# A change to a kernel

A Trainium2 kernel in raw Bass. Each change is traced through the code before it is run; then its result is given, and at the end why.

## The inputs

The reference program's inputs, by name, type and shape:

~~~text
x: float32 [128, 64, 384]
adj: float32 [128, 64, 64]
L0_gnn_W_left: float32 [2, 384, 384]
L0_gnn_W_right: float32 [2, 384, 384]
L0_gnn_W_lin: float32 [2, 384, 384]
L0_gnn_b_lin: float32 [2, 384]
L0_gnn_ln_a: float32 [2, 384]
L0_gnn_ln_b: float32 [2, 384]
L1_gnn_Wl: float32 [2, 384, 384]
L1_gnn_bl: float32 [2, 384]
L1_gnn_Ws: float32 [2, 384, 384]
L1_gnn_bs: float32 [2, 384]
L1_gnn_Wr: float32 [2, 384, 384]
L1_gnn_br: float32 [2, 384]
L1_gnn_ln_w: float32 [2, 384]
L1_gnn_ln_b: float32 [2, 384]
~~~

## The kernel

This version passes the check below. Parts that the changes do not touch are left out, as marked.

~~~python
from contextlib import ExitStack
import numpy as np
import concourse.bass as bass
from concourse import mybir
ALU = mybir.AluOpType
ACT = mybir.ActivationFunctionType
AX = mybir.AxisListType
F32 = mybir.dt.float32
F32R = mybir.dt.float32r
BF16 = mybir.dt.bfloat16
P = 128
NT = 4
TOK = NT * P
STREAMS = 2
# ... lines 15 to 20 stand in the diff
    c = np.zeros((P, C_ALL), np.float32)
    j, i = np.arange(P)[:, None], np.arange(P)[None, :]
# ... lines 23 to 27 left out
def nth(i, unit, per, k):
    return i * (UNITS * per) + (unit * per + k + 1)
# ... lines 30 to 33 left out
class Shared:
    def __init__(self, nc, ctx, H, layers):
        self.H = H
        self.KO = KO = H // P
        self.HC = H + 2
        def sb(name, shape, dt=F32):
            return ctx.enter_context(nc.sbuf_tensor("b_" + name, shape, dt))
        self.const = sb("const", [P, C_ALL])
# ... lines 42 to 47 stand in the diff
        self.bias = sb("bias", [P, 3, layers, H])
        self.gain_f = sb("gain_f", [P, KO])
# ... lines 50 to 54 left out
        self.turn = [ctx.enter_context(nc.psum_tensor(f"b_turn{n}", [P, 512], F32)) for n in range(2)]
        self.work = [ctx.enter_context(nc.psum_tensor(f"b_work{n}", [P, 512], F32)) for n in range(RING)]
        self.score_ps = ctx.enter_context(nc.psum_tensor("b_score_ps", [P, NT, 2, P], F32))
        self.stored = [ctx.enter_context(nc.semaphore(f"b_stored{s}")) for s in range(STREAMS)]
        self.turned, self.turn_read, self.ht_ready, self.score_full = (
            ctx.enter_context(nc.semaphore("b_" + n)) for n in ("turned", "turn_read", "ht_ready", "score_full"))
        self.eye_ready, self.part_set = (ctx.enter_context(nc.semaphore("b_" + n)) for n in ("eye_ready", "part_set"))
        self.folded, self.next_split, self.next_small, self.bank_free = (
# ... lines 63 to 68 stand in the diff
    ht, score_ps = sh.ht[s], sh.score_ps
    for t in range(NT):
        tile = slice(t * P, (t + 1) * P)
        for k in range(sh.KO):
            mm = pe.matmul(score_ps[:, t, :, :], ht[:, k, 0, tile], ht[:, k, :, tile],
                           start=(t % 2 == 0 and k == 0), stop=False, skip_group_check=True)
    mm.then_inc(sh.score_full, 1)
def gated_layers(nc, ctx, sh, x, x_t, adj, adj_t, w_left, w_right, w_lin_t, b_lin, ln_a, ln_b, table, x1,
                 next_w, next_b, next_ln_w, next_ln_b):
    H, KO, HC = sh.H, sh.KO, sh.HC
    const, w_hi, w_lo, x_in, a_tr = sh.const, sh.w_hi, sh.w_lo, sh.x_in, sh.a_tr
    z, turn, score_ps, stored = sh.z, sh.turn, sh.score_ps, sh.stored
    ht_hi, ht_lo = ([h[:, :, half, :] for h in sh.ht] for half in range(2))
    LAYERS = w_left.shape[0]
    B = x.shape[0]
    PASSES = B * x.shape[1] // (TOK * STREAMS)
    SCALE = float(H) ** -0.5
    EPS = 1e-3
    QB, VB = 2 * KO, NT
    WN = QB + 2 * NT
    assert LAYERS == 2 and WN * UNITS % RING == 0 and UNITS * KO % 2 == 0
# ... lines 90 to 95 stand in the diff
        def late(name, shape, dt=F32):
            return ctx.enter_context(nc.sbuf_tensor("g_" + name, shape, dt))
        def sb(name, shape, dt=F32):
            return overlaid.enter_context(nc.sbuf_tensor("g_" + name, shape, dt))
        def sem(name):
            return ctx.enter_context(nc.semaphore("g_" + name))
# ... lines 102 to 116 left out
        foffset = [late(f"foffset{s}", [P, NT]) for s in range(STREAMS)]
        fvar = late("fvar", [P, NT])
        frstd = [late(f"frstd{s}", [P, NT]) for s in range(STREAMS)]
        next_stage = [sb(f"next_stage{n}", [P, KO, H]) for n in range(2)]
        ht_full = sb("ht_full", [P, KO, TOK])
        bias = sb("bias", [P, LAYERS, H])
        x_res = [sb("x_res0", [P, NT, H]), x_res1]
# ... lines 124 to 134 left out
        eye = const[:, C_EYE:C_EYE + P]
# ... lines 136 to 147 left out
        next_stage_in = [sem(f"next_stage_in{n}") for n in range(3)]
        x_split = sem("x_split")
        next_upper, next_split, next_small = sem("next_upper"), sh.next_split, sh.next_small
        x_loaded = [sem(f"x_loaded{s}") for s in range(STREAMS)]
# ... lines 152 to 155 left out
        turned, turn_read, ht_ready = sem("turned"), sem("turn_read"), sem("ht_ready")
# ... lines 157 to 162 left out
        denom_ready, rstd_ready, z_ready = sem("denom_ready"), sem("rstd_ready"), sem("z_ready")
        offset_ready, foffset_ready = sem("offset_ready"), sem("foffset_ready")
# ... lines 165 to 172 left out
        def layer_of(unit):
            return unit % UNITS // STREAMS
        def used(i, use):
            return i * (UNITS * WN) + (use + 1)
        def sync_program(sp):
# ... lines 178 to 207 left out
            def one_pass(i, last):
                for s in range(STREAMS):
                    wait(sp, summed, i * (STREAMS * NT) + (s + 1 - STREAMS) * NT)
                    sp.dma_start(x_res[s][:], x_v[i, s]).then_inc(res_loaded[s], 16)
                    sp.wait_ge(x_split, (i * STREAMS + s + 1) * KO)
                    if not last:
# ... lines 214 to 220 stand in the diff
                        load_adj(i + 1, s)
                    else:
# ... lines 223 to 227 left out
                        store_x1(i, s)
            def store_x1(i, s):
# ... lines 230 to 237 stand in the diff
                    sp.dma_start(a_tr[s][h, :, h], adj_t_v[0, s, b]).then_inc(sh.adj_loaded[s], 16)
            def next_tables():
# ... lines 240 to 254 left out
            def store_last(s):
                store_x1(PASSES - 1, s)
            return store_last
        def tensor_program(pe):
            def turn_block(i, unit, k):
# ... lines 260 to 262 left out
                bank = turn[(s * KO + k) % 2]
                for t in range(NT):
                    mm = pe.transpose(bank[:, t * P:(t + 1) * P], z[s][:, t, k * P:(k + 1) * P], eye)
# ... lines 266 to 280 left out
            def scores(i, unit, turn_next):
# ... lines 282 to 284 left out
                for t in range(NT):
# ... lines 286 to 289 left out
                    for n, (h, q) in enumerate(pairs):
                        mm = pe.matmul(score_ps[:, t, :, :], h, q, start=(n == 0), stop=(n == len(pairs) - 1))
                mm.then_inc(score_full, 1)
            def value(i, unit, t, uses=1):
                layer, s = divmod(unit % UNITS, STREAMS)
                pe.wait_ge((first_split, second_split)[layer], 3)
                bank = work_bank(i, value_use(unit, t))
                pairs = [(h[s][:, k, t * P:(t + 1) * P], w[:, layer, 2, k, :])
                         for k in range(KO) for h, w in three_products(ht_hi, ht_lo, w_hi, w_lo)]
                for n, (h, w) in enumerate(pairs):
                    mm = pe.matmul(bank[:, 0:H], h, w, start=(n == 0), stop=(n == len(pairs) - 1))
                mm.then_inc(work_full, uses)
            def contexts(i, unit):
                pe.wait_ge(prob_lo_ready, nth(i, unit, 1, 0))
                pe.wait_ge(ones_set, nth(i, unit, 1, 0))
                for t in range(NT):
                    pe.wait_ge(v_lo_ready, nth(i, unit, NT, t))
                    bank = work_bank(i, context_use(unit, t))
# ... lines 308 to 322 stand in the diff
                symmetric_scores(pe, sh, 0)
            def one_pass(i, last):
# ... lines 325 to 337 stand in the diff
                        next_scores()
                    contexts(i, unit)
                    if more:
                        for j in range(1, QB):
                            query(i, unit + 1, j).then_inc(work_full, 1)
                        value(i, unit + 1, 0)
                    if turn_next:
                        turn_block(i, unit + 2, 0)
                        turn_block(i, unit + 2, 1)
                    if more:
                        scores(i, unit + 1, turn_next)
            pe.wait_ge(const_in, 16)
            query(0, 0, 0).then_inc(work_full, 1 + NT)
            for j in range(1, QB):
# ... lines 352 to 354 left out
            with pe.Fori(0, PASSES - 1) as i:
                one_pass(i, False)
            one_pass(PASSES - 1, True)
        def scalar_program(act):
            def weight_hi(n):
# ... lines 360 to 366 stand in the diff
            def next_turn_out(k):
                act.wait_ge(sh.turned, k + 1)
                nc.scalar.activation(ht_hi[0][:, k, :], turn[k % 2][:], ACT.Copy).then_inc(sh.turn_read, 1)
            def turn_out(i, unit, k):
                layer, s = divmod(unit % UNITS, STREAMS)
                if layer == 0:
                    act.wait_ge(x_loaded[s], 16 * (i + unit // UNITS + 1))
                    nc.scalar.activation(ht_hi[s][:, k, :], xt_in[s][:, k, :], ACT.Copy).then_inc(turn_read, 1)
                else:
                    act.wait_ge(turned, (i * STREAMS + s) * KO + k + 1)
                    for out in (ht_full[:, k, :], ht_hi[s][:, k, :]):
                        op = nc.scalar.activation(out, turn[(s * KO + k) % 2][:], ACT.Relu,
                                                  bias=shift_f[:, k:k + 1], scale=gain_f[:, k:k + 1])
                    op.then_inc(turn_read, 1)
# ... lines 381 to 391 left out
            def value_hi(i, unit, t):
                act.wait_ge(work_free, used(i, value_use(unit, t)))
                nc.scalar.activation(v_hi[:, t, 0:H], v_full[:, t, :], ACT.Copy).then_inc(v_hi_ready, 1)
            def contexts_out(i, unit):
# ... lines 396 to 398 left out
                for t in range(NT):
                    use = context_use(unit, t)
                    act.wait_ge(work_full, used(i, use))
                    nc.scalar.activation(z[s][:, t, :], work[use % RING][:, 0:HC], ACT.Copy).then_inc(ctx_ready, 1)
            def final_normalise(i, s, tiles=NT):
                act.wait_ge(foffset_ready, i * STREAMS + s + 1)
                for t in range(tiles):
                    nc.scalar.activation(z[s][:, t, 0:H], z[s][:, t, 0:H], ACT.Identity, scale=frstd[s][:, t:t + 1],
                                         bias=foffset[s][:, t:t + 1]).then_inc(x1_ready, 1)
            def normalise(i, s):
                act.wait_ge(offset_ready, i * STREAMS + s + 1)
                for t in range(NT):
                    nc.scalar.activation(z[s][:, t, 0:H], z[s][:, t, 0:H], ACT.Identity, scale=rstd[:, t:t + 1],
                                         bias=offset[:, t:t + 1]).then_inc(z_ready, 1)
            def up_to_contexts(i, unit, last):
                more = not (last and unit == UNITS - 1)
                if more and layer_of(unit + 1) == 1:
                    for k in range(KO):
                        turn_out(i, unit + 1, k)
# ... lines 418 to 430 stand in the diff
                    contexts_out(i, unit)
            def one_pass(i, last):
# ... lines 433 to 559 left out
        def vector_program(dve):
            def weight_lo(n):
                dve.wait_ge(upper_split, n + 1)
                hi, lo = weight_halves[n]
                nc.vector.tensor_tensor(lo, stage[n], hi.bitcast(F32), ALU.subtract).then_inc(first_split, 1)
            def first_x_lo(k):
                dve.wait_ge(turn_read, k + 1)
                nc.vector.tensor_tensor(ht_lo[0][:, k, :], xt_in[0][:, k, :], ht_hi[0][:, k, :].bitcast(F32),
                                        ALU.subtract).then_inc(x_split, 1)
            def turn_lo(i, unit, k):
                s = unit - STREAMS
# ... lines 571 to 576 stand in the diff
                                        ALU.subtract).then_inc(sh.ht_ready, 1)
            def query_lo(i, unit, j):
                d, m = divmod(j, KO)
                dve.wait_ge(q_hi_ready, nth(i, unit, QB, j))
                bank = work[query_use(unit, j) % RING][:].rearrange("p (t i) -> p t i", t=NT)
                op = nc.vector.tensor_tensor(q_lo[:, m, :, d, :], bank, q_hi[:, m, :, d, :].bitcast(F32),
                                             ALU.subtract)
                op.then_inc(work_free, 1)
            def mask_scores(i, unit):
                s = unit % STREAMS
                dve.wait_ge(score_full, nth(i, unit, 1, 0))
                if unit % UNITS < STREAMS:
                    dve.wait_ge(keep_ready[s], i + unit // UNITS + 1)
                nc.vector.tensor_tensor(score_l[:], score_ps[:, :, 0, :], keep_l[s][:], ALU.mult)
                nc.vector.tensor_tensor(score_r[:], score_ps[:, :, 1, :], a_nat[s][:], ALU.mult).then_inc(masked, 1)
                dve.wait_ge(masked, nth(i, unit, 1, 0))
                nc.vector.tensor_tensor(score_l[:], score_l[:], score_r[:], ALU.add).then_inc(score_ready, 1)
# ... lines 594 to 640 left out
            def add_residual(i, s, tiles=range(NT)):
                dve.wait_ge(res_loaded[s], 16 * (i + 1))
                for t in tiles:
                    dve.wait_ge(scaled, i * (STREAMS * NT) + s * NT + t + 1)
                    nc.vector.scalar_tensor_tensor(z[s][:, t, 0:H], z[s][:, t, 0:H], 0.0, x_res[s][:, t, :],
                                                   ALU.max, ALU.add).then_inc(summed, 1)
# ... lines 647 to 649 left out
            def final_var(i, s):
# ... lines 651 to 656 left out
                nc.vector.tensor_tensor(fvar[:], fvar[:], fmv[:, :, 1], ALU.add).then_inc(fvar_ready, 1)
            def final_offset(i, s):
                dve.wait_ge(frstd_ready, i * STREAMS + s + 1)
                nc.vector.scalar_tensor_tensor(foffset[s][:], fmv[:, :, 0], -1.0, frstd[s][:], ALU.mult, ALU.mult)\
                    .then_inc(foffset_ready, 1)
            def one_pass(i, last):
                for unit in range(UNITS):
                    more = not (last and unit == UNITS - 1)
                    layer, s = divmod(unit, STREAMS)
                    if more:
                        variances(i, unit)
# ... lines 668 to 673 stand in the diff
                            gain_and_shift(i, s, 2)
                            gain_and_shift(i, s, 3)
                        up_to_contexts(i, unit + 1, last, s if layer == 1 else None)
            def up_to_contexts(i, unit, last, s):
                more = not (last and unit == UNITS - 1)
                turn_next = more and layer_of(unit + 1) == 1
                if turn_next:
                    turn_lo(i, unit + 1, 0)
# ... lines 682 to 702 stand in the diff
                if more:
                    query_lo(i, unit + 1, 0)
                context_stats(i, unit, 0, more)
                if s is not None:
                    final_stats(i, s, NT - 1)
                context_stats(i, unit, 1, more)
                if s is not None:
# ... lines 710 to 751 left out
def softmax_layers(nc, ctx, sh, gated, x1, adj_t, w_nbr_t, table, out):
    H, KO, HC = sh.H, sh.KO, sh.HC
    const, w_hi, w_lo, x_in, a_tr = sh.const, sh.w_hi, sh.w_lo, sh.x_in, sh.a_tr
    bias, gain_f, shift_f, gain, shift = sh.bias, sh.gain_f, sh.shift_f, sh.gain, sh.shift
    x_loaded, adj_loaded = sh.x_loaded, sh.adj_loaded
    ht, z, turn, score_ps, stored = sh.ht, sh.z, sh.turn, sh.score_ps, sh.stored
    ht_hi, ht_lo = ([h[:, :, half, :] for h in sh.ht] for half in range(2))
    turned, turn_read, ht_ready, score_full = sh.turned, sh.turn_read, sh.ht_ready, sh.score_full
    eye_r, part = sh.eye_r, sh.part
    LAYERS = w_nbr_t[0].shape[0]
    PASSES = x1.shape[0] // (TOK * STREAMS)
    SCALE = float(H) ** -0.5
    SIDES = 3
    VB = NT * SIDES
    WN = VB + NT
    LAST_GT = 1
# ... lines 768 to 773 stand in the diff
    with ExitStack() as block_ctx:
        def sb(name, shape, dt=F32):
            return ctx.enter_context(nc.sbuf_tensor("s_" + name, shape, dt))
        def sem(name):
            return ctx.enter_context(nc.semaphore("s_" + name))
        keep = [[sb(f"keep{s}{n}", [P, NT, P]) for n in range(3)] for s in range(STREAMS)]
        x_res = [sb(f"x_res{s}", [P, NT, H]) for s in range(STREAMS)]
# ... lines 781 to 799 left out
        foffset = [sb(f"foffset{s}", [P, NT]) for s in range(STREAMS)]
        fvar = sb("fvar", [P, NT])
        frstd = [sb(f"frstd{s}", [P, NT]) for s in range(STREAMS)]
        FIRST = 1
        work = sh.work[FIRST:] + sh.work[:FIRST]
# ... lines 805 to 810 stand in the diff
        upper_split, split = sem("upper_split"), sem("split")
        x_copied = [sem(f"x_copied{s}") for s in range(STREAMS)]
# ... lines 813 to 816 left out
        max_ready, bias_ready, sums_ready = sem("max_ready"), sem("bias_ready"), sem("sums_ready")
# ... lines 818 to 821 left out
        stats_ready, mean_ready, total_begun, total_ready, var_ready, rstd_ready, z_ready = (
            sem("stats_ready"), sem("mean_ready"), sem("total_begun"), sem("total_ready"), sem("var_ready"),
            sem("rstd_ready"), sem("z_ready"))
        offset_ready, foffset_ready = sem("offset_ready"), sem("foffset_ready")
        normed, gained, scaled, summed, fstats_ready = sem("normed"), sem("gained"), sem("scaled"), sem("summed"), sem("fstats_ready")
        fmean_ready, fvar_ready, frstd_ready, out_ready = sem("fmean_ready"), sem("fvar_ready"), sem("frstd_ready"), sem("out_ready")
# ... lines 828 to 830 left out
        before = [16 * (PASSES + 1) for _ in range(STREAMS)]
        def freed(i, unit, j):
            return nth(i, unit, WN, j) + RING
        def layer_of(unit):
            return unit % UNITS // STREAMS
        def in_layer(i, unit):
            return (i + unit // UNITS) * STREAMS + unit % STREAMS + 1
        stage = [b[:, 0:KO, 0:H] for b in (x_res[0], x_res[1], x_res[0])]
        block = block_ctx.enter_context(nc.Block())
        @block.sync
        def _(sp):
            store_last = gated_sync(sp)
# ... lines 843 to 869 stand in the diff
                        sp.wait_ge(keep_ready[s], i + 1)
                        load_adj(i + 1, s)
                    if last and s == STREAMS - 1:
                        half = NT // 2
                        sp.wait_ge(out_ready, i * (STREAMS * NT) + NT * s + half)
# ... lines 875 to 877 left out
                    else:
                        sp.wait_ge(out_ready, i * (STREAMS * NT) + NT * (s + 1))
                        sp.dma_start(out_v[i, s], z[s][:, :, 0:H]).then_inc(stored[s], 16)
            one_pass(0, False)
            with sp.Fori(1, PASSES - 1) as i:
                one_pass(i, False)
            one_pass(PASSES - 1, True)
            for s in range(STREAMS):
                sp.wait_ge(stored[s], before[s] + 16 * (PASSES + s))
        @block.tensor
# ... lines 888 to 906 stand in the diff
                return work[(unit * WN + j) % RING]
            def scores(i, unit):
                pe.wait_ge(ht_ready, nth(i, unit, KO, KO - 1))
                pe.wait_ge(sums_ready, nth(i, unit, 1, -1))
                symmetric_scores(pe, sh, unit % STREAMS)
            def fold_parts(i, unit):
                pe.wait_ge(part_copied, nth(i, unit, 1, 0))
                for bank in (0, 2):
                    pe.matmul(score_ps[:, bank:bank + 2, 0, :], eye_r[:], part[:, bank:bank + 2, :],
                              start=False, stop=False, skip_group_check=True)
                for t in range(NT):
                    mm = pe.matmul(score_ps[:, t, 0, :], part[:, t, :], eye_r[:], start=False,
                                   stop=(t == NT - 1), skip_group_check=True)
                mm.then_inc(folded, 1)
            def turn_exponentials(i, unit):
                pe.wait_ge(sums_ready, nth(i, unit, 1, 0))
                for t in range(NT):
                    mm = pe.transpose(turn[0][:, t * P:(t + 1) * P], expo[:, t, :], eye)
                mm.then_inc(exp_turned, 1)
            def values(i, unit, j):
# ... lines 927 to 930 left out
                if side < 2:
                    pe.wait_ge(seeded, nth(i, unit, 2 * NT, 2 * t + side))
                    bank = work[(unit * WN + j) % RING]
                else:
                    bank = work_bank(i, unit, j)
                pairs = [(h[s][:, k, t * P:(t + 1) * P], w[:, layer, side, k, :])
                         for k in range(KO) for h, w in three_products(ht_hi, ht_lo, w_hi, w_lo)]
                for n, (h, w) in enumerate(pairs):
                    mm = pe.matmul(bank[:, 0:H], h, w, start=(n == 0 and side == 2), stop=(n == len(pairs) - 1),
                                   skip_group_check=True)
                mm.then_inc(work_full, 1)
            def contexts(i, unit):
                pe.wait_ge(prob_lo_ready, nth(i, unit, 2, 1))
                for t in range(NT):
                    pe.wait_ge(work_free, freed(i, unit, t * SIDES + 1))
                    bank = work_bank(i, unit, VB + t)
                    pairs = [(p[n][:, t, :], v[:, t, n, :])
                             for n in range(2) for p, v in three_products(prob_hi, prob_lo, v_hi, v_lo)]
                    for n, (p, v) in enumerate(pairs):
                        mm = pe.matmul(bank[:, 0:HC], p, v, start=(n == 0), stop=(n == len(pairs) - 1))
                    mm.then_inc(work_full, 1)
# ... lines 952 to 957 stand in the diff
                    if layer_of(unit) == 1:
# ... lines 959 to 969 stand in the diff
                    if more:
# ... lines 971 to 974 left out
            with pe.Fori(0, PASSES - 1) as i:
                one_pass(i, False)
            one_pass(PASSES - 1, True)
        @block.scalar
        def _(act):
            gated_contexts_out, gated_normalise = gated_scalar(act)
            def weight_hi(n):
                act.wait_ge(stage_in[n], 16)
                nc.scalar.activation(w_hi[:, 1, n], stage[n], ACT.Copy).then_inc(upper_split, 1)
# ... lines 984 to 993 stand in the diff
                    op.then_inc(turn_read, 1)
            def copy_part(i, unit):
                act.wait_ge(score_full, nth(i, unit, 1, 0))
                for b in range(2):
                    h = slice(b * HALF, (b + 1) * HALF)
                    op = nc.scalar.activation(part[h, :, h], score_ps[h, :, 1, h], ACT.Copy)
                op.then_inc(part_copied, 1)
            def exponentials(i, unit):
                if layer_of(unit) == 0:
                    act.wait_ge(folded, nth(i, unit, 1, 0))
                    nc.scalar.activation(raw[0], score_ps[:, :, 0, :], ACT.Exp, scale=SCALE).then_inc(exp_ready, 1)
# ... lines 1005 to 1012 left out
            def probabilities_hi(i, unit):
                for n in range(2):
                    act.wait_ge(prob_ready, nth(i, unit, 2, n))
                    nc.scalar.activation(prob_hi[n][:], side_prob[n], ACT.Copy).then_inc(prob_hi_ready, 1)
            def seed(i, unit, j):
                t, side = value_job(j)
                act.wait_ge(work_free, freed(i, unit, j - RING))
                nc.scalar.activation(work[(unit * WN + j) % RING][:, 0:H], bias[:, side, layer_of(unit), :], ACT.Copy)\
                    .then_inc(seeded, 1)
            def value_hi(i, unit, j):
                t, side = value_job(j)
                act.wait_ge(work_full, nth(i, unit, WN, j))
                nc.scalar.activation(v_hi[:, t, side, 0:H], work[(unit * WN + j) % RING][:, 0:H], ACT.Copy)\
                    .then_inc(v_hi_ready, 1)
            def final_normalise(i, s, tiles=NT):
                act.wait_ge(foffset_ready, i * STREAMS + s + 1)
# ... lines 1029 to 1038 stand in the diff
                seed(i, unit, 0)
                seed(i, unit, 1)
                exponentials(i, unit)
                seed(i, unit, 3)
# ... lines 1043 to 1064 stand in the diff
                if more:
                    copy_part(i, unit + 1)
            def one_pass(i, last, first=False):
                for unit in range(UNITS):
# ... lines 1069 to 1078 stand in the diff
            copy_part(0, 0)
            gated_contexts_out()
            seed(0, 0, 0)
            seed(0, 0, 1)
            exponentials(0, 0)
            seed(0, 0, 3)
            probabilities_hi(0, 0)
            value_hi(0, 0, 0)
            value_hi(0, 0, 1)
            seed(0, 0, 4)
            seed(0, 0, 6)
            gated_normalise(0)
            value_hi(0, 0, 3)
            value_hi(0, 0, 4)
            seed(0, 0, 7)
# ... lines 1094 to 1104 stand in the diff
            one_pass(0, False, first=True)
            with act.Fori(1, PASSES - 1) as i:
                one_pass(i, False)
            one_pass(PASSES - 1, True)
        @block.gpsimd
        def _(pool):
# ... lines 1111 to 1124 left out
            def diagonal(i, unit):
                s = unit % STREAMS
                if layer_of(unit) == 0:
                    pool.wait_ge(keep_ready[s], i + unit // UNITS + 1)
                    pool.wait_ge(sums_ready, nth(i, unit, 1, 0))
                else:
                    pool.wait_ge(exp_turned, in_layer(i, unit))
                nc.gpsimd.tensor_tensor(expo[:], expo[:], keep[s][2][:], ALU.mult).then_inc(diag_ready, 1)
# ... lines 1133 to 1135 left out
            def final_roots(i, s):
                pool.wait_ge(fvar_ready, i * STREAMS + s + 1)
                nc.gpsimd.tensor_tensor(frstd[s][:], fvar[:], power[:], ALU.pow).then_inc(frstd_ready, 1)
            def gain_and_shift(i, s, t):
                done = i * (STREAMS * NT) + s * NT + t + 1
                pool.wait_ge(normed, done)
# ... lines 1142 to 1147 stand in the diff
                    more = not (last and unit == UNITS - 1)
# ... lines 1149 to 1158 stand in the diff
                    if layer == 1:
                        final_roots(i, s)
# ... lines 1161 to 1163 left out
            masks(0, 0, first=True)
# ... lines 1165 to 1170 left out
            diagonal(0, 0)
            masks(0, 1, first=True)
            weight_lo(0)
            weight_lo(1)
            one_pass(0, False, first=True)
            with pool.Fori(1, PASSES - 1) as i:
                one_pass(i, False)
            one_pass(PASSES - 1, True)
        @block.vector
        def _(dve):
# ... lines 1181 to 1189 stand in the diff
                nc.vector.tensor_reduce(row_max[:], score_ps[:, :, 0, :], AX.X, ALU.max).then_inc(max_ready, 1)
                dve.wait_ge(max_ready, done)
                nc.vector.tensor_scalar(exp_bias[:], row_max[:], -SCALE, None, ALU.mult).then_inc(bias_ready, 1)
            def biased_value(i, unit, j):
                layer = layer_of(unit)
                t, side = value_job(j)
                bank = work[(unit * WN + j) % RING]
                if side < 2:
                    dve.wait_ge(v_hi_ready, nth(i, unit, 2 * NT, 2 * t + side))
                    nc.vector.tensor_tensor(v_lo[:, t, side, 0:H], bank[:, 0:H], v_hi[:, t, side, 0:H].bitcast(F32),
                                            ALU.subtract).then_inc(work_free, 1)
# ... lines 1201 to 1260 left out
            def add_residual(i, s, tiles, by_pool=NT):
                dve.wait_ge(x_copied[s], 16 * (i + 1))
                for t in tiles:
                    if t < by_pool:
                        dve.wait_ge(scaled, i * (STREAMS * NT) + s * NT + t + 1)
                    else:
                        dve.wait_ge(own_scaled, t - by_pool + 1)
                    nc.vector.scalar_tensor_tensor(z[s][:, t, 0:H], z[s][:, t, 0:H], 0.0, x_res[s][:, t, :],
                                                   ALU.max, ALU.add).then_inc(summed, 1)
# ... lines 1270 to 1273 left out
            def final_var(i, s):
# ... lines 1275 to 1280 left out
                nc.vector.tensor_tensor(fvar[:], fvar[:], fmv[:, :, 1], ALU.add).then_inc(fvar_ready, 1)
            def final_offset(i, s):
                dve.wait_ge(frstd_ready, i * STREAMS + s + 1)
                nc.vector.scalar_tensor_tensor(foffset[s][:], fmv[:, :, 0], -1.0, frstd[s][:], ALU.mult, ALU.mult)\
                    .then_inc(foffset_ready, 1)
            def final_normalise(i, s):
                dve.wait_ge(foffset_ready, i * STREAMS + s + 1)
                for t in range(NT // 2, NT):
                    nc.vector.tensor_scalar(z[s][:, t, 0:H], z[s][:, t, 0:H], frstd[s][:, t:t + 1], foffset[s][:, t:t + 1],
# ... lines 1290 to 1304 stand in the diff
                    turn_lo(i, unit + 1, 2)
                biased_value(i, unit, 10)
                own_probability(i, unit)
                if s is not None:
                    add_residual(i, s, (0, 1))
                biased_value(i, unit, 11)
                if s is not None:
                    add_residual(i, s, (2, 3))
# ... lines 1313 to 1353 left out
            nc.vector.memset(v_lo[:, :, :, H:HC].bitcast(F32), 0.0)
            biased_value(0, 0, 3)
# ... lines 1356 to 1367 stand in the diff
            gated.residual_and_stats((1,))
            biased_value(0, 0, 10)
# ... lines 1370 to 1373 left out
            one_pass(0, False, first=True)
            with dve.Fori(1, PASSES - 1) as i:
                one_pass(i, False)
            one_pass(PASSES - 1, True)
def resnorm_graph_blocks(nc, x, x_t, adj, adj_t, w, table, out):
    B, S, H = x.shape
    assert S == P // 2 and H % P == 0 and B * S % (TOK * STREAMS) == 0
    x1 = nc.dram_tensor("x1", (B * S, H), F32).ap()
# ... lines 1382 to 1384 left out
        sh = Shared(nc, ctx, H, w["L0_gnn_W_left"].shape[0])
# ... lines 1386 to 1410 left out
~~~

## The check

Each version is built for the chip and then run in the instruction-level simulator with its race detector on. The run must end, and the outputs must be finite and agree with the reference within bounds. A version can fail by a data race, a semaphore race, a deadlock, NaN or inf, wrong values, a read of memory that it has not written, or a refusal by the build. The simulator fills memory that was never written with NaN and refuses most reads of bytes that still belong to an earlier tile.

## Change 1, to the kernel above

~~~diff
--- before.py
+++ after.py
@@ -15,6 +15,8 @@
 UNITS = 4
 RING = 4
 BIG = 1e30
+QUAD = 32
+QUADS = P // QUAD
 C_EYE, C_LE, C_GT, C_LT = 0, 128, 256, 384
 C_ALL = 512
 def constants_table():
@@ -42,6 +44,8 @@
         self.w_hi = sb("w_hi", [P, layers, 3, KO, H], F32R)
         self.w_lo = sb("w_lo", [P, layers, 3, KO, H], F32R)
         self.x_in = [sb(f"x_in{s}", [P, NT, H]) for s in range(STREAMS)]
+        self.x_blocks = [b[:].rearrange("p t h -> p (t h)").rearrange("p (b f) -> p b f", b=TOK // QUAD)
+                         for b in self.x_in]
         self.a_tr = [sb(f"a_tr{s}", [P, NT, P]) for s in range(STREAMS)]
         self.ht = [sb(f"ht{s}", [P, KO, 2, TOK], F32R) for s in range(STREAMS)]
         self.z = [sb(f"z{s}", [P, NT, self.HC]) for s in range(STREAMS)]
@@ -63,6 +67,10 @@
             ctx.enter_context(nc.semaphore("b_" + n)) for n in ("folded", "next_split", "next_small", "bank_free"))
         self.x_loaded = [ctx.enter_context(nc.semaphore(f"b_x_loaded{s}")) for s in range(STREAMS)]
         self.adj_loaded = [ctx.enter_context(nc.semaphore(f"b_adj_loaded{s}")) for s in range(STREAMS)]
+def quarter(q):
+    return slice(q * QUAD, (q + 1) * QUAD)
+def flip_rows(sh, s, k):
+    return sh.x_blocks[s][:, :, k * QUAD:(k + 1) * QUAD]
 def three_products(H_hi, H_lo, W_hi, W_lo):
     return ((H_hi, W_hi), (H_hi, W_lo), (H_lo, W_hi))
 def symmetric_scores(pe, sh, s):
@@ -90,6 +98,7 @@
     x_v = x.rearrange("a n h -> (a n) h").rearrange("(i s t p) h -> i s p t h", s=STREAMS, t=NT, p=P)
     x_t_v = x_t.rearrange("(k p) (i s t) -> i s p k t", p=P, s=STREAMS, t=TOK)
     x1_v = x1.rearrange("(i s t p) h -> i s p t h", s=STREAMS, t=NT, p=P)
+    x1_b = x1.rearrange("(i s b t) (q f) -> i s q t b f", s=STREAMS, b=TOK // QUAD, t=QUAD, q=QUADS)
     adj_v = adj.rearrange("(i s t b) r c -> i s b r t c", s=STREAMS, t=NT, b=2)
     adj_t_v = adj_t.rearrange("(i s t b) r c -> i s b r t c", s=STREAMS, t=NT, b=2)
     with ExitStack() as overlaid:
@@ -214,7 +223,8 @@
                         load_x(i + 1, s)
                     else:
                         sp.wait_ge(stored[s], 16 * 2)
-                        sp.dma_start(x_in[s][:], x1_v[0, s]).then_inc(sh.x_loaded[s], 16)
+                        for q in range(QUADS):
+                            sp.dma_start(sh.x_blocks[s][quarter(q)], x1_b[0, s, q]).then_inc(sh.x_loaded[s], 16)
                 for s in range(STREAMS):
                     sp.wait_ge(prob_ready, nth(i, 2 + s, 1, 0))
                     if not last:
@@ -230,8 +240,9 @@
                 sp.wait_ge(x1_ready, i * (STREAMS * NT) + NT * (s + 1))
                 sp.dma_start(x1_v[i, s], z[s][:, :, 0:H]).then_inc(stored[s], 16)
             def next_weights(n):
-                sp.dma_start(next_stage[n % 2][:], next_w[n][0].rearrange("(k p) o -> p k o", p=P))\
-                    .then_inc(next_stage_in[n], 16)
+                rows = next_w[n][0].rearrange("(q k p) o -> q p k o", q=QUADS, k=KO)
+                for q in range(QUADS):
+                    sp.dma_start(next_stage[n % 2][quarter(q)], rows[q]).then_inc(next_stage_in[n], 16)
             def next_adj(s):
                 for b in range(2):
                     h = slice(b * 64, b * 64 + 64)
@@ -308,15 +319,6 @@
                     for n, (p, v) in enumerate(three_products(prob_hi, prob_lo, v_hi, v_lo)):
                         mm = pe.matmul(bank[:, 0:HC], p[:, t, :], v[:, t, :], start=(n == 0), stop=(n == 2))
                     mm.then_inc(work_full, 1)
-            def next_turn(k):
-                pe.wait_ge(sh.x_loaded[0], 16)
-                if k < 2:
-                    pe.wait_ge(turn_read, nth(PASSES - 1, UNITS - 1, KO, KO - 1))
-                else:
-                    pe.wait_ge(sh.ht_ready, k - 1)
-                for t in range(NT):
-                    mm = pe.transpose(turn[k % 2][:, t * P:(t + 1) * P], x_in[0][:, t, k * P:(k + 1) * P], eye)
-                mm.then_inc(sh.turned, 1)
             def next_scores():
                 pe.wait_ge(sh.ht_ready, KO)
                 pe.wait_ge(score_ready, nth(PASSES - 1, UNITS - 1, 1, 0))
@@ -325,13 +327,8 @@
                 for unit in range(UNITS):
                     more = not (last and unit == UNITS - 1)
                     turn_next = unit < STREAMS
-                    if not more:
-                        next_turn(0)
-                        next_turn(1)
                     for t in range(1, NT):
                         value(i, unit, t, uses=1 if more or t < NT - 1 else 2)
-                        if not more and t == 2:
-                            next_turn(2)
                     if more:
                         query(i, unit + 1, 0).then_inc(work_full, 1)
                     else:
@@ -360,7 +357,7 @@
                 act.wait_ge(stage_in[n], 16)
                 nc.scalar.activation(weight_halves[n][0], stage[n], ACT.Copy).then_inc(upper_split, 1)
             def next_weight_hi(n):
-                act.wait_ge(next_stage_in[n], 16)
+                act.wait_ge(next_stage_in[n], 16 * QUADS)
                 last_use = value_use(1, NT - 1) if n == 2 else query_use(1, QB - 1)
                 act.wait_ge(work_full, used(PASSES - 1, last_use))
                 nc.scalar.activation(w_hi[:, 0, n], next_stage[n % 2][:], ACT.Copy).then_inc(next_upper, 1)
@@ -418,13 +415,12 @@
                 if not more:
                     next_turn_out(0)
                     next_turn_out(1)
+                    next_turn_out(2)
                 exponentials(i, unit)
                 value_hi(i, unit, 0)
                 value_hi(i, unit, 1)
                 probabilities_hi(i, unit)
                 value_hi(i, unit, 2)
-                if not more:
-                    next_turn_out(2)
                 value_hi(i, unit, 3)
                 if more:
                     query_hi(i, unit + 1, 0)
@@ -571,6 +567,14 @@
                 dve.wait_ge(turn_read, nth(i, unit, KO, k))
                 nc.vector.tensor_tensor(ht_lo[s][:, k, :], ht_full[:, k, :], ht_hi[s][:, k, :].bitcast(F32),
                                         ALU.subtract).then_inc(ht_ready, 1)
+            def next_flip(k):
+                dve.wait_ge(sh.x_loaded[0], 16 * QUADS)
+                if k < 2:
+                    dve.wait_ge(turn_read, nth(PASSES - 1, UNITS - 1, KO, KO - 1))
+                else:
+                    dve.wait_ge(sh.ht_ready, k - 1)
+                nc.vector.transpose(turn[k % 2][:].rearrange("p (b t) -> p b t", b=TOK // QUAD), flip_rows(sh, 0, k))\
+                    .then_inc(sh.turned, 1)
             def next_turn_lo(k):
                 dve.wait_ge(sh.turn_read, k + 1)
                 nc.vector.tensor_tensor(ht_lo[0][:, k, :], turn[k % 2][:], ht_hi[0][:, k, :].bitcast(F32),
@@ -668,6 +672,9 @@
                         deviations(i, unit)
                         for j in range(1, QB):
                             query_lo(i, unit + 1, j)
+                            if last and unit == UNITS - 2 and j == QB - 2:
+                                next_flip(0)
+                                next_flip(1)
                             if layer == 1 and j in (2, 3):
                                 gain_and_shift(i, s, j - 2)
                         if layer == 1:
@@ -682,21 +689,23 @@
                 biased_value(i, unit, 0)
                 if turn_next:
                     turn_lo(i, unit + 1, 1)
-                if s is not None:
+                if s is not None and more:
                     add_residual(i, s)
                 if turn_next:
                     turn_lo(i, unit + 1, 2)
-                mask_scores(i, unit)
                 if not more:
                     next_turn_lo(0)
+                    next_flip(2)
+                    next_turn_lo(1)
+                    next_turn_lo(2)
+                mask_scores(i, unit)
                 biased_value(i, unit, 1)
                 probabilities(i, unit)
                 biased_value(i, unit, 2)
-                if not more:
-                    next_turn_lo(1)
-                    next_turn_lo(2)
                 probabilities_lo(i, unit)
                 biased_value(i, unit, 3, uses=1 if more else 2)
+                if not more:
+                    add_residual(i, s)
                 if s is not None:
                     for t in range(NT - 1):
                         final_stats(i, s, t)
@@ -768,6 +777,7 @@
     HALF = P // 2
     assert LAYERS == 2 and WN * UNITS % RING == 0 and UNITS * KO % 2 == 0
     x_v = x1.rearrange("(i s t p) h -> i s p t h", s=STREAMS, t=NT, p=P)
+    x_b = x1.rearrange("(i s b t) (q f) -> i s q t b f", s=STREAMS, b=TOK // QUAD, t=QUAD, q=QUADS)
     out_v = out.rearrange("a n h -> (a n) h").rearrange("(i s t p) h -> i s p t h", s=STREAMS, t=NT, p=P)
     adj_t_v = adj_t.rearrange("(i s t b) r c -> i s b r t c", s=STREAMS, t=NT, b=2)
     gated_sync, gated_tensor, gated_scalar, gated_gpsimd, gated_vector = gated
@@ -805,6 +815,7 @@
         eye = const[:, C_EYE:C_EYE + P]
         raw = [b[:].rearrange("p (t i) -> p t i", t=NT) for b in turn]
         side_prob = (raw[1], raw[0])
+        flipped = [score_ps[:, 2 * b:2 * b + 2].rearrange("p t d j -> p (t d j)") for b in range(2)]
         def over_tiles(c):
             return const[:, c:c + P].unsqueeze(1).to_broadcast([P, NT, P])
         stage_in = [sem(f"stage_in{n}") for n in range(SIDES)]
@@ -843,27 +854,26 @@
             def load_weight(n):
                 sp.dma_start(stage[n], w_nbr_t[n][1].rearrange("(k p) o -> p k o", p=P)).then_inc(stage_in[n], 16)
             def load_x(i, s):
-                sp.dma_start(x_in[s][:], x_v[i, s]).then_inc(x_loaded[s], 16)
+                for q in range(QUADS):
+                    sp.dma_start(sh.x_blocks[s][quarter(q)], x_b[i, s, q]).then_inc(x_loaded[s], 16)
             def load_adj(i, s):
                 for b in range(2):
                     h = slice(b * 64, b * 64 + 64)
                     sp.dma_start(a_tr[s][h, :, h], adj_t_v[i, s, b]).then_inc(adj_loaded[s], 16)
             sp.wait_ge(folded, 1)
+            store_last(0)
             load_weight(0)
             load_weight(1)
-            store_last(0)
             sp.wait_ge(split, 1)
             load_weight(2)
             store_last(1)
             sp.wait_ge(split, SIDES)
             def one_pass(i, last):
                 for s in range(STREAMS):
-                    sp.wait_ge(x_loaded[s], 16 * (i + 1))
                     wait(sp, summed, i * (STREAMS * NT) + (s + 1 - STREAMS) * NT)
-                    sp.dma_start(x_res[s][:], x_in[s][:]).then_inc(x_copied[s], 16)
+                    sp.dma_start(x_res[s][:], x_v[i, s]).then_inc(x_copied[s], 16)
                     if not last:
                         sp.wait_ge(turned, nth(i, s, KO, KO - 1))
-                        sp.wait_ge(x_copied[s], 16 * (i + 1))
                         load_x(i + 1, s)
                 for s in range(STREAMS):
                     if not last:
@@ -888,19 +898,15 @@
         def _(pe):
             gated_tensor(pe)
             def turn_block(i, unit, k):
-                layer, s = divmod(unit % UNITS, STREAMS)
-                src = x_in[s] if layer == 0 else z[s]
-                if layer == 0:
-                    pe.wait_ge(x_loaded[s], i * 16 + 16 * (unit // UNITS + 1))
-                else:
-                    pe.wait_ge(z_ready, i * (STREAMS * NT) + NT * (s + 1))
+                s = unit % STREAMS
+                pe.wait_ge(z_ready, i * (STREAMS * NT) + NT * (s + 1))
                 if k < 2:
                     pe.wait_ge(prob_lo_ready, nth(i, unit - 1, 2, 1))
                 else:
                     pe.wait_ge(ht_ready, nth(i, unit, KO, k - 2))
                 bank = turn[(unit * KO + k) % 2]
                 for t in range(NT):
-                    mm = pe.transpose(bank[:, t * P:(t + 1) * P], src[:, t, k * P:(k + 1) * P], eye)
+                    mm = pe.transpose(bank[:, t * P:(t + 1) * P], z[s][:, t, k * P:(k + 1) * P], eye)
                 mm.then_inc(turned, 1)
             def work_bank(i, unit, j):
                 pe.wait_ge(work_free, freed(i, unit, j - RING))
@@ -952,6 +958,7 @@
             def one_pass(i, last):
                 for unit in range(UNITS):
                     more = not (last and unit == UNITS - 1)
+                    turn_next = more and layer_of(unit + 1) == 1
                     fold_parts(i, unit)
                     for j in range(4):
                         values(i, unit, j)
@@ -959,11 +966,11 @@
                         turn_exponentials(i, unit)
                     for j in range(4, 9):
                         values(i, unit, j)
-                    if more:
+                    if turn_next:
                         turn_block(i, unit + 1, 0)
                         turn_block(i, unit + 1, 1)
                     values(i, unit, 9)
-                    if more:
+                    if turn_next:
                         turn_block(i, unit + 1, 2)
                     for j in range(10, VB):
                         values(i, unit, j)
@@ -984,10 +991,11 @@
             def turn_out(i, unit, k):
                 layer, s = divmod(unit % UNITS, STREAMS)
                 act.wait_ge(turned, nth(i, unit, KO, k))
+                if layer == 0:
+                    nc.scalar.activation(ht_hi[s][:, k, :], flipped[k % 2], ACT.Copy).then_inc(turn_read, 1)
+                    return
                 bank = turn[(unit * KO + k) % 2]
-                if layer == 0:
-                    nc.scalar.activation(ht_hi[s][:, k, :], bank[:], ACT.Copy).then_inc(turn_read, 1)
-                else:
+                if layer == 1:
                     for out_ in (ht_hi[s][:, k, :], bank[:]):
                         op = nc.scalar.activation(out_, bank[:], ACT.Relu, bias=shift_f[:, k:k + 1],
                                                   scale=gain_f[:, k:k + 1])
@@ -1029,10 +1037,10 @@
                 for t in range(tiles):
                     nc.scalar.activation(z[s][:, t, 0:H], z[s][:, t, 0:H], ACT.Identity, scale=frstd[s][:, t:t + 1],
                                          bias=foffset[s][:, t:t + 1]).then_inc(out_ready, 1)
-            def normalise(i, unit, more):
+            def normalise(i, unit, tiles):
                 layer, s = divmod(unit, STREAMS)
                 act.wait_ge(offset_ready, nth(i, unit, 1, 0))
-                for t in range(NT if layer == 0 or more else LAST_GT):
+                for t in tiles:
                     nc.scalar.activation(z[s][:, t, 0:H], z[s][:, t, 0:H], ACT.Identity, scale=rstd[:, t:t + 1],
                                          bias=offset[:, t:t + 1]).then_inc((z_ready, normed)[layer], 1)
             def first_half(i, unit):
@@ -1043,22 +1051,26 @@
                 value_hi(i, unit, 0)
                 value_hi(i, unit, 1)
                 seed(i, unit, 4)
-                seed(i, unit, 6)
             def second_half(i, unit, more, tail):
-                value_hi(i, unit, 3)
-                value_hi(i, unit, 4)
-                seed(i, unit, 7)
+                flip_next = more and layer_of(unit + 1) == 0
+                turn_next = more and layer_of(unit + 1) == 1
                 probabilities_hi(i, unit)
+                value_hi(i, unit, 6)
+                seed(i, unit, 9)
+                if flip_next:
+                    turn_out(i, unit + 1, 0)
+                value_hi(i, unit, 7)
+                seed(i, unit, 10)
+                if flip_next:
+                    turn_out(i, unit + 1, 1)
                 if tail:
                     gated_normalise(1)
-                value_hi(i, unit, 6)
-                seed(i, unit, 9)
-                value_hi(i, unit, 7)
-                seed(i, unit, 10)
+                if turn_next:
+                    turn_out(i, unit + 1, 0)
+                    turn_out(i, unit + 1, 1)
+                value_hi(i, unit, 9)
                 if more:
-                    for k in range(KO):
-                        turn_out(i, unit + 1, k)
-                value_hi(i, unit, 9)
+                    turn_out(i, unit + 1, 2)
                 value_hi(i, unit, 10)
                 if tail:
                     weight_hi(2)
@@ -1069,10 +1081,16 @@
                     more = not (last and unit == UNITS - 1)
                     if more:
                         first_half(i, unit + 1)
-                    normalise(i, unit, more)
-                    if more:
+                        seed(i, unit + 1, 6)
+                        normalise(i, unit, (0, 1))
+                        value_hi(i, unit + 1, 3)
+                        normalise(i, unit, (2, 3))
+                        value_hi(i, unit + 1, 4)
+                        seed(i, unit + 1, 7)
                         second_half(i, unit + 1, not (last and unit == UNITS - 2), first and unit == 0)
-                    if unit >= STREAMS:
+                    else:
+                        normalise(i, unit, range(LAST_GT))
+                    if last and unit >= STREAMS:
                         final_normalise(i, unit - STREAMS, tiles=NT if more else NT // 2)
             act.wait_ge(sh.part_set, 1)
             act.wait_ge(sh.next_small, 16 * 7)
@@ -1094,11 +1112,12 @@
             weight_hi(0)
             value_hi(0, 0, 6)
             seed(0, 0, 9)
+            turn_out(0, 1, 0)
             value_hi(0, 0, 7)
             seed(0, 0, 10)
-            for k in range(KO):
-                turn_out(0, 1, k)
+            turn_out(0, 1, 1)
             value_hi(0, 0, 9)
+            turn_out(0, 1, 2)
             value_hi(0, 0, 10)
             copy_part(0, 1)
             weight_hi(1)
@@ -1142,6 +1161,10 @@
                 nc.gpsimd.tensor_tensor(z[s][:, t, 0:H], z[s][:, t, 0:H], gain[:], ALU.mult).then_inc(gained, 1)
                 pool.wait_ge(gained, done)
                 nc.gpsimd.tensor_tensor(z[s][:, t, 0:H], z[s][:, t, 0:H], shift[:], ALU.add).then_inc(scaled, 1)
+            def final_normalise(s):
+                for t in range(NT):
+                    nc.gpsimd.tensor_scalar(z[s][:, t, 0:H], z[s][:, t, 0:H], frstd[s][:, t:t + 1],
+                                            foffset[s][:, t:t + 1], ALU.mult, ALU.add).then_inc(out_ready, 1)
             def one_pass(i, last, first=False):
                 for unit in range(UNITS):
                     layer, s = divmod(unit, STREAMS)
@@ -1149,10 +1172,16 @@
                     roots(i, unit)
                     if first and unit == 0:
                         gated_final_roots(1)
+                    if unit == 0 and not first:
+                        final_normalise(1)
+                    if unit == UNITS - 1 and not last:
+                        final_normalise(0)
                     if layer == 1:
                         for t in range(NT if more else LAST_GT):
                             gain_and_shift(i, s, t)
-                    if more:
+                            if t == 1:
+                                diagonal(i, unit + 1)
+                    elif more:
                         diagonal(i, unit + 1)
                     if first and unit == 0:
                         weight_lo(2)
@@ -1181,9 +1210,18 @@
             gated = gated_vector(dve)
             def turn_lo(i, unit, k):
                 s = unit % STREAMS
+                full = flipped[k % 2] if layer_of(unit) == 0 else turn[(unit * KO + k) % 2][:]
                 dve.wait_ge(turn_read, nth(i, unit, KO, k))
-                nc.vector.tensor_tensor(ht_lo[s][:, k, :], turn[(unit * KO + k) % 2][:],
-                                        ht_hi[s][:, k, :].bitcast(F32), ALU.subtract).then_inc(ht_ready, 1)
+                nc.vector.tensor_tensor(ht_lo[s][:, k, :], full, ht_hi[s][:, k, :].bitcast(F32),
+                                        ALU.subtract).then_inc(ht_ready, 1)
+            def flip_block(i, unit, k):
+                s = unit % STREAMS
+                dve.wait_ge(x_loaded[s], 16 * QUADS * (i + unit // UNITS + 1))
+                dve.wait_ge(sums_ready, nth(i, unit, 1, -1))
+                if k >= 2:
+                    dve.wait_ge(ht_ready, nth(i, unit, KO, k - 2))
+                nc.vector.transpose(flipped[k % 2].rearrange("p (b t) -> p b t", b=TOK // QUAD), flip_rows(sh, s, k))\
+                    .then_inc(turned, 1)
             def maximum(i, unit):
                 done = in_layer(i, unit)
                 dve.wait_ge(folded, nth(i, unit, 1, 0))
@@ -1290,15 +1328,23 @@
                                             ALU.mult, ALU.add).then_inc(last_ready, 1)
             def up_to_contexts(i, unit, last, s):
                 more = not (last and unit == UNITS - 1)
+                flip_next = more and layer_of(unit + 1) == 0
+                turn_next = more and layer_of(unit + 1) == 1
                 probabilities(i, unit)
                 for j in range(3, 6):
                     biased_value(i, unit, j)
+                    if flip_next and j < 5:
+                        flip_block(i, unit + 1, j - 3)
                 probabilities_lo(i, unit)
                 biased_value(i, unit, 6)
                 biased_value(i, unit, 7)
+                if flip_next:
+                    turn_lo(i, unit + 1, 0)
+                    flip_block(i, unit + 1, 2)
                 biased_value(i, unit, 8)
                 if more:
-                    turn_lo(i, unit + 1, 0)
+                    turn_lo(i, unit + 1, 1 if flip_next else 0)
+                if turn_next:
                     turn_lo(i, unit + 1, 1)
                 biased_value(i, unit, 9)
                 if more:
@@ -1356,12 +1402,15 @@
             gated.gain_and_shift(2)
             biased_value(0, 0, 4)
             gated.gain_and_shift(3)
+            flip_block(0, 1, 0)
             biased_value(0, 0, 5)
+            flip_block(0, 1, 1)
             biased_value(0, 0, 6)
             gated.residual_and_stats((0,))
             biased_value(0, 0, 7)
+            turn_lo(0, 1, 0)
+            flip_block(0, 1, 2)
             biased_value(0, 0, 8)
-            turn_lo(0, 1, 0)
             turn_lo(0, 1, 1)
             biased_value(0, 0, 9)
             turn_lo(0, 1, 2)
~~~

### Trace

1. Hunks in order.
- QUAD=32 and QUADS=4 are added. `x_blocks` is a view of `x_in`, with `quarter`, `flip_rows`, `x1_b`.
- The gated sync load of x1 becomes four DMAs on `sh.x_loaded`. `next_weights` becomes four DMAs on `next_stage_in`.
- PE `next_turn` goes. DVE `next_flip` fills `turn` and increments `sh.turned`.
- Gated ACT and DVE order changes: `next_turn_out(2)` and `next_turn_lo` come earlier, `add_residual` later in the last unit.
- Softmax adds `x_b` and `flipped` (views of `score_ps`). `load_x` takes four DMAs, `x_res` loads from DRAM, `store_last(0)` moves up.
- PE turns layer 1 only. ACT `turn_out`, `normalise`, `first_half` and `second_half` are reordered.
- Pool gains `final_normalise` and an earlier `diagonal`. DVE gains `flip_block`, with a new order.

2. Does the feature permutation agree? KO=3 (blocks 0, 1, 2), so H=384. `x_blocks` is [128,16,96]. Partition 32q+t, block b, column f holds token 32b+t, feature 96q+f. Transposing each 32x32 block of columns 32k..32k+31 puts feature 96q+32k+p on partition 32q+p, at column 32b+t. The weights use `"(q k p) o -> q p k o"`: the same feature 96q+32k+p. Scores contract ht with itself, so any permutation serves. Layer 1 weights keep `(k p)`, and layer 1 is turned by PE from `z`, whose feature order is natural. Agreement holds.

3. Is the operand legal? The Trainium skill's VectorE page gives VectorE a transpose in 32x32 blocks, and its PSUM page lets VectorE write 4-byte dtypes there. F32 input of 16 runs of 32 and output of 512 words fill one bank. `flipped[b]` is `score_ps[:, 2b:2b+2]`: 2*2*128=512 words, bank b. The skill does not say more about the 3-D form.

4. DMA counts. Each of four DMAs adds 16: 64 per load. `next_flip` waits 16*QUADS=64, and `flip_block` waits 64*(pass+1). The next `load_x(i+1,s)` follows `turned >= nth(i,s,KO,KO-1)`, hence after all three flips of that stream, each behind its own wait. At pass 0, stream 1, unit 1: turned 6. `next_weight_hi` waits 64 on one of three separate semaphores. No wait can be met by mixed loads.

5. `next_flip(0)` and `(1)` run on DVE at unit 2, j=4 of the last pass. They wait for `turn_read >= i*12+12`, which ACT reaches in `up_to_contexts` of unit 2, before query work for unit 3. SP's x load for stream 0 needs only `x_split` and `stored[0]` from earlier work. So no cycle. `next_flip(2)` waits for `sh.ht_ready>=1`, given by `next_turn_lo(0)` just before it; that waited for ACT's read of bank 0. ACT's third `next_turn_out` waits for turned 3, then DVE's `next_turn_lo(2)` waits for turn_read 3. In `up_to_contexts` of the last unit DVE has only `biased_value(3,0)` before these; gated `value_hi` copies `v_full` after `work_free`, so that step need not wait for ACT's later `value_hi`. Closed.

6. Does writing ht[0] earlier hit PE readers? ACT and DVE have passed the values and contexts of unit 2, the last user of ht[0]. Unit 3 uses ht[1]. The moved `add_residual` still precedes `final_stats`.

7. Softmax flips overwrite `score_ps`. Can old scores still be read? `flip_block` waits for `sums_ready nth(i,unit,1,-1)`, the same condition PE's `scores` uses before overwriting both banks. PE then waits for the third `ht_ready`, which follows all reads of `flipped` by ACT and DVE. The first score matmul on each bank has start=True, and DVE writes leave the bits alone, by the skill's PSUM page. Flip 2 reuses bank 0 behind `ht_ready` of block 0.

8. `turned` now has two producers. Unit 1 (values 4..6) is DVE. Unit 2 (7..9) is PE, behind `prob_lo_ready` of unit 1, after the flips. Unit 3 is PE, 10..12. Unit 4's flips (13..15) come after DVE's `turn_lo(3,2)`, which rests on ACT's read after turned 12. Ordered.

9. Softmax cycle check, unit u with flip_next. DVE: bv3, flip0, bv4, flip1, bv5, probabilities_lo, bv6, bv7, turn_lo0, flip2, bv8, turn_lo1, bv9, turn_lo2. ACT: value_hi 3, 4, seed 7, probabilities_hi, value_hi 6, seed 9 (needs bv5), turn_out0, value_hi 7, seed 10 (needs bv6), turn_out1, value_hi 9, turn_out2. bv7 needs value_hi 7, which needs only flip0. turn_out2 needs flip2, which precedes bv9. No cycle. For turn_next, turn_out 0 and 1 rest on PE blocks issued before `values(9)`. From value_hi 6 on, ACT's startup order follows the same interleaving; DVE's has flip0 and flip1 each one `biased_value` later, still ahead of bv5 and bv6.

10. Start of softmax: `store_last(0)` waits for x1_ready from `gated_normalise(0)`, which ACT runs before `weight_hi(0)`. `store_last(1)` needs `gated_normalise(1)`, which still precedes `weight_hi(2)`. No cycle. `x_res` reads `x_v[i,s]` later than `load_x` reads the same rows. For pass 0 SP waited for stored 32.

11. Pool `diagonal` at t==1: ACT's two first `normed` follow `seed(unit+1,6)`, as before, and need no diagonal. On the last unit the range is 1, so no diagonal is called.

12. Pool `final_normalise(s)` reads `foffset[s]`, written by DVE, with no wait on `foffset_ready`. Is it ordered? It follows `roots(i, unit)`, one unit after `final_roots`. If `roots` waits for DVE's variances and `final_offset` precedes them in DVE's program, the order is transitive, and covers frstd and z too. The lines of `roots` and of DVE's `one_pass` are left out, so this cannot be settled; the placement straight after `roots` is consistent with such cover.

13. Coverage of outputs: Pool handles stream 0 at unit 3 of every pass but the last and stream 1 at unit 0 of every pass but the first; ACT handles the last pass. `out_ready` counts 8 per pass with order kept, since ACT's last-pass increments follow later Pool roots. SP's store of stream 1 now completes at unit 0 of the next pass, before `contexts_out` of unit 1 needs `stored[1]`. Closed.

14. Forecast: no printed line shows a fault. The riskiest new access is Pool's read of `foffset[s]`, a possible data race if `final_offset` comes after the variances; `roots(i, unit)` directly ahead is the line that would close it. The riskiest printed one, the flip into `score_ps`, is closed by `dve.wait_ge(sums_ready, nth(i, unit, 1, -1))`. A pass is the likelier result.

Verdict before the run: it passes the check (chance of passing: 70 in 100).

### Result

The version passed the check. It also gave the right result on a Trainium2 chip.

## Why change 1 passed

A near version failed with a data race:

~~~text
RaceCondition: Single-core race (core 0)
WRITE(s_x_res1) without proper synchronization with prior op READ(g_x_res0) which is DVE instruction #1259, but this WRITE is only synchronized with DVE instructions through #1258. The current op is SDMA packets on HWDGE queue of SP (qSPDynamicHW) engines 0,1,2,3,4,5,6,7,8,9,10,11,12,13,14,15 (#154 on engine 0).
[cut]
~~~

From that version to this one:

~~~diff
--- before.py
+++ after.py
@@ -862,7 +862,7 @@
                     sp.dma_start(a_tr[s][h, :, h], adj_t_v[i, s, b]).then_inc(adj_loaded[s], 16)
             sp.wait_ge(folded, 1)
+            store_last(0)
             load_weight(0)
             load_weight(1)
-            store_last(0)
             sp.wait_ge(split, 1)
             load_weight(2)
@@ -1162,6 +1162,5 @@
                 pool.wait_ge(gained, done)
                 nc.gpsimd.tensor_tensor(z[s][:, t, 0:H], z[s][:, t, 0:H], shift[:], ALU.add).then_inc(scaled, 1)
-            def final_normalise(i, s):
-                pool.wait_ge(foffset_ready, i * STREAMS + s + 1)
+            def final_normalise(s):
                 for t in range(NT):
                     nc.gpsimd.tensor_scalar(z[s][:, t, 0:H], z[s][:, t, 0:H], frstd[s][:, t:t + 1],
@@ -1175,7 +1174,7 @@
                         gated_final_roots(1)
                     if unit == 0 and not first:
-                        final_normalise(i - 1, 1)
+                        final_normalise(1)
                     if unit == UNITS - 1 and not last:
-                        final_normalise(i, 0)
+                        final_normalise(0)
                     if layer == 1:
                         for t in range(NT if more else LAST_GT):
~~~

The weak place is memory shared between the two stages. `stage` makes `load_weight(1)` write `s_x_res1`, and the message shows that this overlaps `g_x_res0`. `add_residual(i, s)` reads that buffer, in the last unit with s=0.

In the old kernel that call stood before `mask_scores`. `next_scores` waits for the last `score_ready`, and `folded` comes after it, so `sp.wait_ge(folded, 1)` covered the reads. The change moves the call behind `biased_value(i, unit, 3, ...)`, and `folded` no longer covers it.

`store_last(0)`, now ahead of both loads, closes the gap. It waits for `x1_ready`, which ACT raises after `foffset_ready`. DVE raises that after the residual and its statistics.

The near version issued the loads first. Its message names the SP DMA write of `s_x_res1` against DVE #1259, ordered only through #1258. Likely #1258 is the last `biased_value`, whose `v_lo_ready` PE awaits in `contexts`, and #1259 is the first residual tile. The rule comes from the message and the code: a DMA that overwrites overlaid memory whose last reader is another engine's compute instruction, as DVE's is here, needs a wait that covers that reader.

The trace in hindsight. The forecast was right, but no step closed the real risk. Step 6 saw that "The moved `add_residual` still precedes `final_stats`" and step 10 checked `store_last(0)` only for a cycle; neither asked who overwrites `g_x_res0`.

Step 13, "`out_ready` counts 8 per pass", is false for the last pass. ACT gives 4 + 2 = 6 there, and DVE signals the other two tiles on `last_ready`.

Step 9, value_hi 7 "needs only flip0", is false. ACT issues it behind seed 9 too, which needs bv5; both precede bv7, so there is still no cycle. Step 5, the load "needs only `x_split` and `stored[0]`", leaves out the `summed` wait that SP passes first; for s=0 it asks only for the previous pass's stream 0, so its conclusion stands.

Step 12 rested on the left-out `roots`. The passing run settles that doubt about `foffset` for the checker. Step 13's claim on `stored[1]` also rested on left-out lines.

To carry over. When a read of a buffer that a later stage overlays is moved later, recheck that the waits before the overwriting DMA still come after that read. A reordering of stores and loads on SP may carry that order.
